# A change to a kernel

A Trainium2 kernel in raw Bass for eight cores. Each change is traced through the code before it is run; then its result is given, and at the end why.

## The inputs

From the reference program:

~~~python
kernel_name = 'mk_seq_postln_d1_jaxref_2048_18c506'
~~~

The reference program's inputs, by name, type and shape, before any split over the cores:

~~~text
L0_attn_x: float32 [2, 4096, 2048]
L0_attn_wq: float32 [2048, 2048]
L0_attn_wk: float32 [2048, 2048]
L0_attn_wv: float32 [2048, 2048]
L0_attn_wo: float32 [2048, 2048]
L0_attn_fq1_w: float32 [128, 128]
L0_attn_fq1_b: float32 [128]
L0_attn_fq2_w: float32 [128, 128]
L0_attn_fq2_b: float32 [128]
L0_attn_fk1_w: float32 [128, 128]
L0_attn_fk1_b: float32 [128]
L0_attn_fk2_w: float32 [128, 128]
L0_attn_fk2_b: float32 [128]
L0_attn_norm_w: float32 [128]
L0_ffn_W_g: float32 [8192, 2048]
L0_ffn_W_u: float32 [8192, 2048]
L0_ffn_W_d: float32 [2048, 8192]
~~~

## The kernel

This version passes the check below. Parts that the changes do not touch are left out, as marked.

~~~python
import contextlib
import numpy as np
import concourse.bass as bass
import concourse.mybir as mybir
from concourse.bass_utils import run_bass_kernel_spmd
F32 = mybir.dt.float32
BF16 = mybir.dt.bfloat16
AF = mybir.ActivationFunctionType
ALU = mybir.AluOpType
AX = mybir.AxisListType
H, DK, D, T, R, NCORE = 16, 128, 2048, 1024, 8192, 8
SCALE = float(DK) ** -0.5
G = 4
NCH = 8
OWN = 6
NT = G * NCH
MAGIC = 1.5 * 2.0 ** 23
NR = R // 128
RING = 5
PRING = 10
def jk(n, h):
    g, c = divmod(n, NCH)
    return 40 * g + (4 * c if c <= OWN else 32) + h
def jq(n, h):
    return jk(n, h) + 4
def nsu(g, i):
    return 13 * g + i
def build_nc():
    nc = bass.Bass("TRN2", target_bir_lowering=False)
    def din(name, shape):
        return nc.dram_tensor(name, shape, F32, kind="ExternalInput").ap()
# ... lines 32 to 42 left out
    out = nc.dram_tensor("out", [8, 128, D], F32, kind="ExternalOutput").ap()
    root = contextlib.ExitStack()
    with root:
        base = -(-nc.sbuf_base // 64) * 64
        def at(name, kib, ncols, dtype):
            return nc.alloc_sbuf_tensor_at(name, [128, ncols], dtype, offset=base + int(kib * 1024))
        PS = [root.enter_context(nc.psum_tensor(f"ps{i}", [128, 512], F32)) for i in range(8)]
        def sem(name):
            return root.enter_context(nc.semaphore(name))
        fT = [at(f"fT{i}", 0.25 * i, 128, BF16) for i in range(4)]
        mask4 = at("mask4", 1, 512, BF16)
        bc = at("bc", 2, 5, F32)
        eps5 = at("eps5", 2.0625, 1, F32)
        eps8 = at("eps8", 2.125, 1, F32)
        mag = at("mag", 2.1875, 1, F32)
        ssq = [at(f"ssq{i}", 2.25 + 0.0625 * i, 4, F32) for i in range(2)]
        srt = [at(f"srt{i}", 2.375 + 0.0625 * i, 4, F32) for i in range(2)]
        rst = [at(f"rst{i}", 2.5 + 0.0625 * i, 4, F32) for i in range(2)]
        st = [at(f"st{i}", 2.75 + 0.25 * i, 24, F32) for i in range(2)]
        mv = [at(f"mv{i}", 3.25 + 0.0625 * i, 2, F32) for i in range(2)]
        sd = [at(f"sd{i}", 3.375 + 0.0625 * i, 1, F32) for i in range(2)]
        rs = [at(f"rs{i}", 3.5 + 0.0625 * i, 1, F32) for i in range(2)]
# ... lines 65 to 71 left out
        nm = [at(f"nm{i}", 4.5 + 0.0625 * i, 1, F32) for i in range(2)]
        ox = at("ox", 6, 8 * 2048, BF16)
        oxv = ox[:, :].rearrange("p (t j c) -> p t j c", j=16, c=128)
# ... lines 75 to 88 left out
        iot = at("iot", 194, 512, F32)
# ... lines 90 to 94 left out
        wob = [at(f"wob{j}", wo_at[j // 4] + 4 * (j % 4), 2048, BF16) for j in range(H)]
        acc_at = [70, 78, 102, 110, 158, 134, 142, 150]
        acc = [at(f"acc{t}", acc_at[t], D, F32) for t in range(8)]
        tq = at("tq", 194, D, F32)
        qb = [at("qb0", 202, D, BF16), at("qb1", 166, D, BF16)]
# ... lines 100 to 109 left out
        c_dv = sem("c_dv")
        d_f = [sem(f"d_f{i}") for i in range(4)]
# ... lines 112 to 134 left out
        v_or = sem("v_or")
        d_ot = [sem(f"d_ot{s}") for s in range(2)]
        v_nw = sem("v_nw")
        d_wo = [sem(f"d_wo{j}") for j in range(H)]
        d_xr = [sem(f"d_xr{t}") for t in range(8)]
        p_wo = sem("p_wo")
        v_u = sem("v_u")
        v_st = sem("v_st")
        v_mv = sem("v_mv")
        a_sd = sem("a_sd")
        v_sm = sem("v_sm")
        v_y = sem("v_y")
        a_s2 = sem("a_s2")
        a_t = sem("a_t")
        v_cl = sem("v_cl")
        v_q = sem("v_q")
        d_xq = [sem(f"d_xq{t}") for t in range(8)]
        d_g = [sem(f"d_g{s}") for s in range(RING)]
        d_u = [sem(f"d_u{s}") for s in range(RING)]
# ... lines 154 to 163 left out
        v_n = sem("v_n")
        a_n = sem("a_n")
        d_out = sem("d_out")
        def ups(lo, hi):
            for rt in range(lo, hi):
                if rt < 3:
                    if rt == 0:
                        for half in range(2):
                            for r in range(3):
                                yield 3 * half + r, r, half
                    continue
                for half in range(2):
                    yield 2 * rt + half, rt, half
        def up_done(rt):
            return 3 + rt + 1 if rt < 3 else 2 * rt + 2
        block = root.enter_context(nc.Block())
        @block.tensor
        def _(e):
            def xq_(n, q):
                return xs[n % 3][q][:, :].rearrange("p (d t) -> p d t", t=512)
            def headchain(n, h, w, dsem, bank):
                g = n // NCH
                e.wait_ge(dsem[h], 16 * (g + 1))
                wv_ = w[h][:, :].rearrange("p (d e) -> p d e", e=128)
                for q in range(4):
                    e.wait_ge(d_x[n % 3][q], 16 * (n // 3 + 1))
                    for i in range(4):
                        dt = 4 * q + i
                        m = e.matmul(PS[bank][:, :], wv_[:, dt, :], xq_(n, q)[:, i, :],
                                     start=(dt == 0), stop=(dt == 15))
                m.then_inc(p_kq, 1)
            def K(n, h):
                if h >= 2:
                    e.wait_ge(v_kb, jk(n, h - 2) + 1)
                elif n > 0:
                    if n % NCH == 7 or n % NCH == 0:
                        e.wait_ge(v_kb, jq(n - 1, 2 + h) + 1)
                    else:
                        e.wait_ge(a_v, 4 * (n - 1) + 3 + h)
                headchain(n, h, wkb, d_wk, h % 2)
            def Q(n, h):
                if h >= 2:
                    e.wait_ge(v_kb, jq(n, h - 2) + 1)
                else:
                    e.wait_ge(a_v, 4 * n + 3 + h)
                headchain(n, h, wqb, d_wq, h % 2)
            def V(n, tt):
                g = n // NCH
                if tt >= 2:
                    e.wait_ge(a_v, 4 * n + tt - 1)
                else:
                    e.wait_ge(v_kb, jk(n, 2 + tt) + 1)
                for q in range(4):
                    e.wait_ge(d_wv[q], 16 * (g + 1))
                    wv_ = wvb[q][:, :].rearrange("p (d e) -> p d e", e=512)
                    for i in range(4):
                        dt = 4 * q + i
                        m = e.matmul(PS[tt % 2][:, :], xq_(n, q)[:, i, tt * 128:(tt + 1) * 128],
                                     wv_[:, i, :], start=(dt == 0), stop=(dt == 15))
                m.then_inc(p_v, 1)
            def F(j, which):
                e.wait_ge(v_kb, j + 1)
                if j > 0:
                    e.wait_ge(a_t1, j)
                e.matmul(PS[2][:, :], fT[which][:, :], kb[j % 3][:, :],
                         start=True, stop=True).then_inc(p_f1, 1)
                if j > 0:
                    e.wait_ge(v_pr, j)
                e.matmul(PS[3][:, :], fT[which + 1][:, :], kb[j % 3][:, :],
                         start=True, stop=True).then_inc(p_f2, 1)
            def SU(n, tiles, first):
                g = n // NCH
                s = n % 3
                for t in tiles:
                    for h in range(4):
                        m = e.matmul(PS[4 + g % 2][:, h * 128:(h + 1) * 128], ktv[s][:, h, t, :],
                                     vtv[s][:, t, h * 128:(h + 1) * 128],
                                     start=(first and t == 0 and h == 0), stop=(h == 3),
                                     skip_group_check=True)
                m.then_inc(p_su, 1)
            def SUchunk(n):
                g = n // NCH
                e.wait_ge(d_kt[n % 3], 16 * (n // 3 + 1))
                e.wait_ge(a_v, 4 * n + 4)
                if n % NCH == 0 and g >= 2:
                    e.wait_ge(a_sb, 8 * (g - 2) + 8)
                SU(n, range(4), n % NCH == 0)
            def SC(g, i):
                n = g * NCH + OWN + i // 4
                t, k = i % 4, 8 * g + i
                e.wait_ge(v_pr, jq(n, 3) + 1)
                if k > 0:
                    e.wait_ge(v_ms, k)
                for h in range(4):
                    m = e.matmul(PS[6][:, h * 128:(h + 1) * 128], kfv[n % 3][:, h, t, :],
                                 q2v[n % 2][:, h, t, :], start=(h == 0), stop=(h == 3))
                m.then_inc(p_sc, 1)
            def OU(g, i):
                n = g * NCH + OWN + i // 4
                t, k = i % 4, 8 * g + i
                e.wait_ge(v_ms, k + 1)
                e.wait_ge(a_sb, k + 1)
                e.wait_ge(a_v, 4 * n + 4)
                if k > 0:
                    e.wait_ge(v_or, k)
                for h in range(4):
                    o_ = PS[7][:, h * 128:(h + 1) * 128]
                    e.matmul(o_, ms[k % 2][:, h * 128:(h + 1) * 128],
                             vtv[n % 3][:, t, h * 128:(h + 1) * 128],
                             start=(h == 0), stop=False)
                    m = e.matmul(o_, q2v[n % 2][:, h, t, :], sbf[k % 2][:, h * 128:(h + 1) * 128],
                                 start=False, stop=(h == 3))
                m.then_inc(p_o, 1)
                if i < 7:
                    e.wait_ge(d_kt[n % 3], 16 * (n // 3 + 1))
                    SU(n, [t], False)
            for i in range(4):
                e.wait_ge(d_f[i], 16)
            for n in range(NT):
                g, c = divmod(n, NCH)
                K(n, 0)
                if n > 0 and (c == 7 or c == 0):
                    F(jq(n - 1, 3), 0)
                if c == 1 and g > 0:
# ... lines 288 to 295 left out
                F(jk(n, 1), 2)
                if c == 0 and g > 0:
                    OU(g - 1, 4)
                    SC(g - 1, 5)
                K(n, 3)
                F(jk(n, 2), 2)
                if 0 < c <= OWN:
                    SUchunk(n - 1)
                if c == 7:
                    OU(g, 0)
                    SC(g, 1)
                V(n, 0)
                F(jk(n, 3), 2)
                if c == 0 and g > 0:
# ... lines 310 to 314 left out
                    SC(g, 2)
                V(n, 2)
                if c == 0 and g > 0:
                    OU(g - 1, 6)
                    SC(g - 1, 7)
                V(n, 3)
                if c == 7:
                    OU(g, 2)
                    SC(g, 3)
                if c >= OWN:
                    Q(n, 0)
                    Q(n, 1)
                    F(jq(n, 0), 0)
                    if c == 7:
                        OU(g, 3)
                    Q(n, 2)
                    F(jq(n, 1), 0)
                    Q(n, 3)
                    F(jq(n, 2), 0)
            def wo_part(tt, os_, lo, hi):
                for jt in range(lo, hi):
                    e.wait_ge(d_wo[jt], 16)
                    m = e.matmul(PS[os_][:, :], oxv[:, tt, jt, :],
                                 wob[jt][:, os_ * 512:(os_ + 1) * 512],
                                 start=(jt == 0), stop=(jt == 15))
                if hi == 16:
                    m.then_inc(p_wo, 1)
            def wo_first(tt, os_):
                if tt > 0:
                    e.wait_ge(v_u, 4 * (tt - 1) + os_ + 1)
                e.wait_ge(v_nw, 16 + tt + 1)
                wo_part(tt, os_, 0, 12)
            def wo_last(tt):
                e.wait_ge(v_nw, 24 + tt + 1)
                for os_ in range(4):
                    wo_part(tt, os_, 12, 16)
            last = jq(NT - 1, 3)
            e.wait_ge(v_kb, last)
            wo_first(0, 0)
            F(last, 0)
# ... lines 355 to 367 left out
            for tt in range(1, 8):
                for os_ in range(4):
                    wo_first(tt, os_)
                    if tt == 1 and os_ == 1:
                        OU(3, 7)
                wo_last(tt)
            def up(k, rt, half):
                s = rt % RING
                if k < 6:
                    for t in range(4 * half, 4 * half + 4):
                        e.wait_ge(d_xq[t], 16)
                if k < 4:
                    e.wait_ge(v_u, 32)
                for ps, ring, sg_, dn, pd in ((k % 2, gb, a_gs, a_g, p_g), (2 + k % 2, ub, a_us, v_p, p_u)):
                    w_ = ring[s][:, :].rearrange("p (d r) -> p d r", r=128)
                    e.wait_ge(sg_, rt + 1)
                    if k >= 2:
                        e.wait_ge(dn, k - 1)
                    for dt in range(16):
                        m = e.matmul(PS[ps][:, :], w_[:, dt, :], oxv[:, 4 * half:4 * half + 4, dt, :],
                                     start=(dt == 0), stop=(dt == 15))
                    m.then_inc(pd, 1)
            def down(rg, os_, tt, i):
                if i >= 4:
                    e.wait_ge(v_a, i - 3)
                for r in range(8):
                    m = e.matmul(PS[4 + i % 4][:, :], pb[(8 * rg + r) % PRING][:, tt * 128:(tt + 1) * 128],
                                 dbv[os_][:, r, :], start=(r == 0), stop=(r == 7))
                m.then_inc(p_d, 1)
            def down_group(rg):
                e.wait_ge(v_p, up_done(8 * rg + 7))
                if rg == 0:
                    e.wait_ge(v_or, 32)
                for a in range(32):
                    os_, tt = (a // 8, a % 8) if rg < 7 else (a % 4, a // 4)
                    e.wait_ge(a_ds, 4 * rg + os_ + 1)
                    down(rg, os_, tt, 32 * rg + a)
# ... lines 405 to 412 left out
        def _(e):
            def evac(j, bank):
                e.wait_ge(p_kq, j + 1)
                if j >= 3:
                    e.wait_ge(p_f2, j - 2)
                e.tensor_copy(kb[j % 3][:, :], PS[bank][:, :]).then_inc(v_kb, 1)
            def product(j, b2, dst):
                e.wait_ge(p_f2, j + 1)
                e.wait_ge(a_t1, j + 1)
                e.scalar_tensor_tensor(dst, PS[3][:, :], bc[:, b2:b2 + 1], t1[j % 2][:, :],
                                       op0=ALU.add, op1=ALU.mult).then_inc(v_pr, 1)
            def kproduct(n, h):
                if h == 0 and n >= 3:
                    e.wait_ge(d_kt[n % 3], 16 * (n // 3))
                    if n % NCH in (1, 2):
                        e.wait_ge(p_sc, 8 * (n // NCH) - (4 if n % NCH == 1 else 0))
                product(jk(n, h), 3, kfm[n % 3][:, h * 512:(h + 1) * 512])
            def qproduct(n, h):
                g = n // NCH
                if h == 0 and g > 0:
                    e.wait_ge(p_o, 8 * (g - 1) + (4 if n % NCH == OWN else 8))
                product(jq(n, h), 1, q2[n % 2][:, h * 512:(h + 1) * 512])
            def mask(g, i):
                k = 8 * g + i
                e.wait_ge(p_sc, k + 1)
                if k >= 2:
                    e.wait_ge(p_o, k - 1)
                e.tensor_tensor(ms[k % 2][:, :], PS[6][:, :], mask4[:, :], op=ALU.mult).then_inc(v_ms, 1)
            def sums(g, i):
                k = 8 * g + i
                e.wait_ge(a_sq, k + 1)
                e.reduce_sum(ssq[k % 2][:, :], sq[:, :].rearrange("p (h e) -> p h e", e=128),
                             axis=AX.X).then_inc(v_sq, 1)
            def scale(g, i):
                k = 8 * g + i
                e.wait_ge(a_sr, k + 1)
                e.reciprocal(rst[k % 2][:, :], srt[k % 2][:, :]).then_inc(v_rs, 1)
                e.wait_ge(v_rs, k + 1)
                if k >= 2:
                    e.wait_ge(d_ot[k % 2], 16 * (k // 2))
                e.tensor_tensor(orm[k % 2][:, :].rearrange("p (h e) -> p h e", e=128),
                                PS[7][:, :].rearrange("p (h e) -> p h e", e=128),
                                rst[k % 2][:, :].unsqueeze(2).to_broadcast([128, 4, 128]),
                                op=ALU.mult).then_inc(v_or, 1)
            def normw(g, i):
                k = 8 * g + i
                o_ = oxv[:, i, 4 * g:4 * g + 4, :]
                e.wait_ge(d_ot[k % 2], 16 * (k // 2 + 1))
                e.tensor_scalar(o_, o_, bc[:, 4:5], None, op0=ALU.mult).then_inc(v_nw, 1)
            e.wait_ge(c_po, 1)
            e.tensor_scalar(mask4[:, :], iot[:, :], 0.0, None, op0=ALU.is_ge).then_inc(c_dv, 1)
            e.wait_ge(d_c, 16)
            e.tensor_scalar(bc[:, 0:1], bc[:, 0:1], SCALE, None, op0=ALU.mult).then_inc(c_dv, 1)
            e.wait_ge(c_dv, 2)
            for n in range(NT):
                g, c = divmod(n, NCH)
                evac(jk(n, 0), 0)
                if n > 0 and (c == 7 or c == 0):
                    qproduct(n - 1, 3)
                if c == 1 and g > 0:
                    normw(g - 1, 6)
                    sums(g - 1, 7)
                evac(jk(n, 1), 1)
                if c == 1 and g > 0:
                    scale(g - 1, 7)
                kproduct(n, 0)
                if c == 7:
                    mask(g, 0)
                if c == 0 and g > 0:
                    mask(g - 1, 4)
                    normw(g - 1, 3)
                evac(jk(n, 2), 0)
                kproduct(n, 1)
                if c == 1 and g > 0:
                    normw(g - 1, 7)
                if c == 0 and g > 0:
                    sums(g - 1, 4)
                    mask(g - 1, 5)
                evac(jk(n, 3), 1)
                if c == 0 and g > 0:
                    scale(g - 1, 4)
                kproduct(n, 2)
                if c == 7:
                    sums(g, 0)
                    mask(g, 1)
                kproduct(n, 3)
                if c == 7:
                    scale(g, 0)
                if c == 0 and g > 0:
                    normw(g - 1, 4)
                    sums(g - 1, 5)
                    mask(g - 1, 6)
                    scale(g - 1, 5)
                if c == 7:
                    sums(g, 1)
                    mask(g, 2)
                    scale(g, 1)
                    normw(g, 0)
                if c == 0 and g > 0:
                    normw(g - 1, 5)
                    sums(g - 1, 6)
                    mask(g - 1, 7)
                    scale(g - 1, 6)
                if c == 7:
                    sums(g, 2)
                    mask(g, 3)
                    scale(g, 2)
                    normw(g, 1)
                if c >= OWN:
                    evac(jq(n, 0), 0)
                    evac(jq(n, 1), 1)
                    qproduct(n, 0)
                    if c == 7:
                        sums(g, 3)
                    evac(jq(n, 2), 0)
                    if c == 7:
                        scale(g, 3)
                        normw(g, 2)
                    qproduct(n, 1)
                    evac(jq(n, 3), 1)
                    qproduct(n, 2)
            def resid(tt, os_):
                i = 4 * tt + os_
                r = tt % 2
                u_ = acc[tt][:, os_ * 512:(os_ + 1) * 512]
                e.wait_ge(p_wo, i + 1)
                if os_ == 0:
                    e.wait_ge(d_xr[tt], 16)
                e.tensor_tensor(u_, PS[os_][:, :], u_, op=ALU.add).then_inc(v_u, 1)
                e.wait_ge(v_u, i + 1)
                if tt >= 2 and os_ == 0:
                    e.wait_ge(v_mv, tt - 1)
                e.bn_stats(st[r][:, os_ * 6:(os_ + 1) * 6], u_).then_inc(v_st, 1)
            SM = 5
            def stats(tt):
                r = tt % 2
                e.wait_ge(v_st, 4 * tt + 4)
                if tt >= 2:
                    e.wait_ge(a_sd, tt - 1)
                e.bn_aggr(mv[r][:, :], st[r][:, :]).then_inc(v_mv, 1)
            def quant1(tt):
                r = tt % 2
                b = SM * tt
                e.wait_ge(a_sd, tt + 1)
                e.reciprocal(rs[r][:, :], sd[r][:, :]).then_inc(v_sm, 1)
                e.wait_ge(v_sm, b + 1)
                e.tensor_scalar(acc[tt][:, :], acc[tt][:, :], mv[r][:, 0:1], rs[r][:, :],
                                op0=ALU.subtract, op1=ALU.mult).then_inc(v_y, 1)
                if tt >= 2:
                    e.wait_ge(a_s2, tt - 1)
                e.tensor_scalar(vy[r][:, :], mv[r][:, 1:2], rs[r][:, :], rs[r][:, :],
                                op0=ALU.mult, op1=ALU.mult).then_inc(v_sm, 1)
                e.wait_ge(v_y, tt + 1)
                e.reduce_max(am[r][:, :], acc[tt][:, :], axis=AX.X,
                             apply_absolute_value=True).then_inc(v_sm, 1)
                e.wait_ge(v_sm, b + 3)
                e.reciprocal(ra[r][:, :], am[r][:, :]).then_inc(v_sm, 1)
                e.wait_ge(v_sm, b + 4)
                if tt >= 2:
                    e.wait_ge(a_t, tt - 1)
                e.tensor_scalar(qs[r][:, :], ra[r][:, :], 127.0, None, op0=ALU.mult).then_inc(v_sm, 1)
            def quant2(tt):
                r = tt % 2
                e.wait_ge(a_s2, tt + 1)
                e.reciprocal(rs2[r][:, :], sd2[r][:, :]).then_inc(v_cl, 1)
                e.wait_ge(v_cl, 3 * tt + 1)
                e.tensor_scalar(ds_[r][:, :], am[r][:, :], rs2[r][:, :], 1.0 / 127.0,
                                op0=ALU.mult, op1=ALU.mult).then_inc(v_cl, 1)
                e.wait_ge(a_t, tt + 1)
                e.tensor_scalar(tq[:, :], tq[:, :], MAGIC - 128.0, MAGIC + 127.0,
                                op0=ALU.max, op1=ALU.min).then_inc(v_cl, 1)
                e.wait_ge(v_cl, 3 * tt + 3)
                if tt >= 2:
                    e.wait_ge(d_xq[tt - 2], 16)
                e.tensor_scalar(qb[r][:, :], tq[:, :], MAGIC, ds_[r][:, :],
                                op0=ALU.subtract, op1=ALU.mult).then_inc(v_q, 1)
            qproduct(NT - 1, 3)
            mask(3, 4)
            normw(3, 3)
            sums(3, 4)
            mask(3, 5)
            scale(3, 4)
            sums(3, 5)
            mask(3, 6)
            scale(3, 5)
            normw(3, 4)
            for os_ in range(4):
                resid(0, os_)
            sums(3, 6)
            mask(3, 7)
            scale(3, 6)
            normw(3, 5)
            stats(0)
            sums(3, 7)
            scale(3, 7)
            normw(3, 6)
            quant1(0)
            normw(3, 7)
            for tt in range(1, 8):
                for os_ in range(2):
                    resid(tt, os_)
                quant2(tt - 1)
                for os_ in range(2, 4):
                    resid(tt, os_)
                stats(tt)
                quant1(tt)
            quant2(7)
            def mul(k, rt, half):
                s = rt % PRING
                e.wait_ge(p_u, k + 1)
                e.wait_ge(a_g, k + 1)
                if rt >= PRING and half == 0:
                    e.wait_ge(p_d, 32 * ((rt - PRING) // 8 + 1))
                e.tensor_tensor(pb[s][:, half * 512:(half + 1) * 512], PS[2 + k % 2][:, :],
                                sg[k % 2][:, :], op=ALU.mult).then_inc(v_p, 1)
            def add(rg, os_, tt, i):
                o_ = acc[tt][:, os_ * 512:(os_ + 1) * 512]
                e.wait_ge(p_d, i + 1)
                e.tensor_tensor(o_, PS[4 + i % 4][:, :], o_, op=ALU.add).then_inc(v_a, 1)
            e.wait_ge(p_wo, 32)
            for rg in range(8):
                for k, rt, half in ups(8 * rg + (1 if rg > 0 else 0), 8 * rg + 8):
                    mul(k, rt, half)
                if rg < 7:
                    for k, rt, half in ups(8 * rg + 8, 8 * rg + 9):
                        mul(k, rt, half)
                if rg == 0:
                    e.wait_ge(a_t, 8)
                else:
                    e.wait_ge(v_a, 32 * rg)
                for a in range(32):
                    os_, tt = (a // 8, a % 8) if rg < 7 else (a % 4, a // 4)
                    add(rg, os_, tt, 32 * rg + a)
                    if rg == 7:
                        e.wait_ge(v_a, 32 * rg + a + 1)
                        if tt >= 2 and os_ == 0:
                            e.wait_ge(v_n, 7 * (tt - 2) + 5)
                        e.bn_stats(st[tt % 2][:, os_ * 6:(os_ + 1) * 6],
                                   acc[tt][:, os_ * 512:(os_ + 1) * 512]).then_inc(v_n, 1)
                        if os_ == 3:
                            r = tt % 2
                            b = 7 * tt
                            e.wait_ge(v_n, b + 4)
                            if tt >= 2:
                                e.wait_ge(a_n, 2 * (tt - 2) + 1)
                            e.bn_aggr(mv[r][:, :], st[r][:, :]).then_inc(v_n, 1)
                            e.wait_ge(a_n, 2 * tt + 1)
                            e.reciprocal(rs[r][:, :], sd[r][:, :]).then_inc(v_n, 1)
                            e.wait_ge(v_n, b + 6)
                            e.scalar_tensor_tensor(nm[r][:, :], mv[r][:, 0:1], -1.0, rs[r][:, :],
                                                   op0=ALU.mult, op1=ALU.mult).then_inc(v_n, 1)
        @block.scalar
        def _(e):
            def bias1(j, b1, scale):
                e.wait_ge(p_f1, j + 1)
                if j >= 2:
                    e.wait_ge(v_pr, j - 1)
                e.activation(t1[j % 2][:, :], PS[2][:, :], AF.Identity, bias=bc[:, b1:b1 + 1],
                             scale=scale).then_inc(a_t1, 1)
            def kbias(n, h):
                bias1(jk(n, h), 2, 1.0)
            def qbias(n, h):
                bias1(jq(n, h), 0, SCALE)
            def vevac(n, tt):
                e.wait_ge(p_v, 4 * n + tt + 1)
                if tt == 0 and n >= 3:
# ... lines 679 to 684 left out
                    else:
                        e.wait_ge(p_o, 8 * g + 8)
                e.copy(vtm[n % 3][:, tt * 512:(tt + 1) * 512], PS[tt % 2][:, :]).then_inc(a_v, 1)
            def cast(g, i):
                k = 8 * g + i
                e.wait_ge(p_su, nsu(g, 6 + i))
                if k >= 2:
                    e.wait_ge(p_o, k - 1)
                e.copy(sbf[k % 2][:, :], PS[4 + g % 2][:, :]).then_inc(a_sb, 1)
            def square(g, i):
                k = 8 * g + i
                e.wait_ge(p_o, k + 1)
                if k > 0:
                    e.wait_ge(v_sq, k)
                e.activation(sq[:, :], PS[7][:, :], AF.Square).then_inc(a_sq, 1)
            def roots(g, i):
                k = 8 * g + i
                e.wait_ge(v_sq, k + 1)
                if k >= 2:
                    e.wait_ge(v_rs, k - 1)
                e.activation(srt[k % 2][:, :], ssq[k % 2][:, :], AF.Sqrt, bias=eps5[:, :],
                             scale=1.0 / DK).then_inc(a_sr, 1)
            def o_tail(g, i):
                square(g, i)
                roots(g, i)
                if i < 7:
                    cast(g, i + 1)
            e.wait_ge(c_po, 4)
            e.wait_ge(c_dv, 2)
            for n in range(NT):
                g, c = divmod(n, NCH)
                if n > 0 and (c == 7 or c == 0):
                    qbias(n - 1, 3)
                if c == 1 and g > 0:
                    o_tail(g - 1, 7)
# ... lines 720 to 749 left out
            o_tail(3, 5)
            o_tail(3, 6)
            def dev(tt):
                r = tt % 2
                e.wait_ge(v_mv, tt + 1)
                e.activation(sd[r][:, :], mv[r][:, 1:2], AF.Sqrt, bias=eps5[:, :]).then_inc(a_sd, 1)
            def dev2(tt):
                r = tt % 2
                e.wait_ge(v_sm, 5 * tt + 2)
                if tt >= 2:
                    e.wait_ge(v_cl, 3 * (tt - 2) + 1)
                e.activation(sd2[r][:, :], vy[r][:, :], AF.Sqrt, bias=eps8[:, :]).then_inc(a_s2, 1)
                e.wait_ge(v_sm, 5 * tt + 5)
                if tt > 0:
                    e.wait_ge(v_q, tt)
                e.activation(tq[:, :], acc[tt][:, :], AF.Identity, bias=mag[:, :],
                             scale=qs[r][:, :]).then_inc(a_t, 1)
            def signs(rt):
                s = rt % RING
                e.wait_ge(d_g[s], 16 * (rt // RING + 1))
                e.sign(gb[s][:, :], gb[s][:, :]).then_inc(a_gs, 1)
                e.wait_ge(d_u[s], 16 * (rt // RING + 1))
                e.sign(ub[s][:, :], ub[s][:, :]).then_inc(a_us, 1)
            def dsigns(k):
                e.wait_ge(d_d[k % 4], 16 * (k // 4 + 1))
                e.sign(db[k % 4][:, :], db[k % 4][:, :]).then_inc(a_ds, 1)
            dev(0)
            o_tail(3, 7)
            dev2(0)
            for tt in range(1, 8):
                dev(tt)
                dev2(tt)
                if tt in (4, 5):
                    signs(tt - 4)
            def silu(k):
                e.wait_ge(p_g, k + 1)
                if k >= 2:
                    e.wait_ge(v_p, k - 1)
                e.activation(sg[k % 2][:, :], PS[k % 2][:, :], AF.Silu).then_inc(a_g, 1)
            signs(2)
            for k in range(2 * NR):
                silu(k)
                if k % 2 == 1:
                    rt = (k - 1) // 2 + 3
                    if rt < NR:
                        signs(rt)
                    if (k // 2) % 2 == 0:
                        dsigns(k // 4)
            for tt in range(8):
                r = tt % 2
                e.wait_ge(v_n, 7 * tt + 5)
                e.activation(sd[r][:, :], mv[r][:, 1:2], AF.Sqrt, bias=eps5[:, :]).then_inc(a_n, 1)
                e.wait_ge(v_n, 7 * tt + 7)
                e.activation(acc[tt][:, :], acc[tt][:, :], AF.Identity, bias=nm[r][:, :],
                             scale=rs[r][:, :]).then_inc(a_n, 1)
        @block.gpsimd
        def _(e):
            def load(dst, src, sem_):
                e.dma_start(out=dst, in_=src).then_inc(sem_, 16)
            def xload(n):
                if n >= 3:
                    m = n - 3
                    if m % NCH >= OWN:
                        e.wait_ge(p_kq, jq(m, 3) + 1)
                    else:
                        e.wait_ge(p_v, 4 * m + 4)
                for q in range(4):
                    load(xs[n % 3][q][:, :], xT[n % NCH, q], d_x[n % 3][q])
            def kload(g, h):
                if g > 0:
                    e.wait_ge(p_kq, jk(8 * g - 1, h) + 1)
                load(wkb[h][:, :], wk[4 * g + h], d_wk[h])
            def qload(g):
                for h in range(4):
                    if g > 0:
                        e.wait_ge(p_kq, jq(8 * g - 1, h) + 1)
                    load(wqb[h][:, :], wq[4 * g + h], d_wq[h])
            def vload(g):
                if g > 0:
                    e.wait_ge(p_v, 4 * (8 * g - 1) + 4)
                for q in range(4):
                    load(wvb[q][:, :], wv[g, q], d_wv[q])
# ... lines 832 to 855 left out
            def woload(j):
                load(wob[j][:, :], wo[j], d_wo[j])
# ... lines 858 to 878 left out
            for s in range(2):
                e.wait_ge(d_ot[s], 256)
            e.wait_ge(v_or, 32)
            def guload(rt):
                s = rt % RING
                if rt >= RING:
                    o = rt - RING
                    k = 3 + o if o < 3 else 2 * o + 1
                    e.wait_ge(p_u, k + 1)
                load(gb[s][:, :], wg[rt], d_g[s])
                load(ub[s][:, :], wu[rt], d_u[s])
            def dload(k):
                rg, os_ = divmod(k, 4)
                if rg > 0:
                    e.wait_ge(p_d, 32 * (rg - 1) + 8 * (os_ + 1))
                load(db[os_][:, :], wd[rg, os_], d_d[os_])
# ... lines 895 to 900 left out
            dload(1)
            e.wait_ge(v_q, 8)
            dload(2)
            dload(3)
            for rt in range(5, NR):
                guload(rt)
                rg, r = divmod(rt, 8)
                if rg > 0 and r >= 4:
                    dload(4 * rg + r - 4)
            for tt in range(8):
                e.wait_ge(a_n, 2 * tt + 2)
                e.dma_start(out=out[tt], in_=acc[tt][:, :]).then_inc(d_out, 16)
            e.wait_ge(d_out, 128)
        @block.sync
        def _(e):
            def ktr(n):
                e.wait_ge(v_pr, jk(n, 3) + 1)
                if n >= 3:
                    g, c = divmod(n - 3, NCH)
                    if c < OWN:
                        e.wait_ge(p_su, nsu(g, c) + 1)
                    else:
                        e.wait_ge(p_su, nsu(g, 10 if c == OWN else 13))
                e.dma_start_transpose(out=ktm[n % 3][:, :].rearrange("p (b d) -> p b d", d=128),
                                      in_=kfm[n % 3][:, :]).then_inc(d_kt[n % 3], 16)
            def otr(g, i):
                k = 8 * g + i
                e.wait_ge(v_or, k + 1)
                e.dma_start_transpose(out=oxv[:, i, 4 * g:4 * g + 4, :],
                                      in_=orm[k % 2][:, :]).then_inc(d_ot[k % 2], 16)
            for n in range(NT):
                g, c = divmod(n, NCH)
                if c == 1 and g > 0:
                    otr(g - 1, 7)
                if c == 0 and g > 0:
                    otr(g - 1, 4)
                ktr(n)
                if c == 0 and g > 0:
                    otr(g - 1, 5)
                    otr(g - 1, 6)
                if c == 7:
                    for i in range(4):
                        otr(g, i)
            for i in range(4, 8):
                otr(3, i)
            for tt in range(8):
                e.wait_ge(v_q, tt + 1)
                e.wait_ge(p_wo, 4 * tt + 4)
                e.dma_start_transpose(out=oxv[:, tt, :, :], in_=qb[tt % 2][:, :]).then_inc(d_xq[tt], 16)
    return nc
_NC_CACHE = None
def kernel(L0_attn_x, L0_attn_wq, L0_attn_wk, L0_attn_wv, L0_attn_wo,
           L0_attn_fq1_w, L0_attn_fq1_b, L0_attn_fq2_w, L0_attn_fq2_b,
           L0_attn_fk1_w, L0_attn_fk1_b, L0_attn_fk2_w, L0_attn_fk2_b,
           L0_attn_norm_w, L0_ffn_W_g, L0_ffn_W_u, L0_ffn_W_d):
    def a32(a):
        return np.asarray(a, dtype=np.float32)
    def lay(a):
        return np.ascontiguousarray(a)
    def heads(w):
        w = a32(w)
        n = w.shape[0] // 128
        return lay(w.reshape(n, 128, 16, 128).transpose(0, 3, 2, 1)).reshape(n, 128, 2048)
    def quarters(w):
        w = a32(w)
        n = w.shape[0] // 512
        return lay(w.reshape(n, 512, 4, 4, 128).transpose(0, 2, 4, 3, 1)).reshape(n, 4, 128, 2048)
    x = a32(L0_attn_x)
    wd = a32(L0_ffn_W_d)
    ws = {
        "wk": heads(L0_attn_wk), "wq": heads(L0_attn_wq), "wv": quarters(L0_attn_wv),
        "wo": lay(a32(L0_attn_wo).T).reshape(H, 128, D),
        "wg": heads(L0_ffn_W_g), "wu": heads(L0_ffn_W_u),
        "wd": lay(wd.reshape(4, 512, 8, 8, 128).transpose(2, 0, 4, 3, 1)).reshape(8, 4, 128, 4096),
        "fw": lay(np.stack([a32(a).T for a in (L0_attn_fq1_w, L0_attn_fq2_w,
                                               L0_attn_fk1_w, L0_attn_fk2_w)])),
        "cols": lay(np.stack([a32(a) for a in (L0_attn_fq1_b, L0_attn_fq2_b, L0_attn_fk1_b,
                                               L0_attn_fk2_b, L0_attn_norm_w)], axis=1)),
    }
    in_maps = []
    for c in range(NCORE):
        b, q = c // 4, c % 4
        n = T * (q + 1)
        xkv = np.zeros((4 * T, D), dtype=np.float32)
        xkv[4 * T - n:] = x[b, :n]
        m = {"xT": quarters(xkv), "xr": lay(x[b, q * T:(q + 1) * T]).reshape(8, 128, D)}
        m.update(ws)
        in_maps.append(m)
    global _NC_CACHE
    if _NC_CACHE is None:
        _NC_CACHE = build_nc()
    res = run_bass_kernel_spmd(_NC_CACHE, in_maps, core_ids=list(range(NCORE)))
    outa = np.empty((2, 4096, D), dtype=np.float32)
    for c in range(NCORE):
        b, q = c // 4, c % 4
        outa[b, q * T:(q + 1) * T] = res.results[c]["out"].reshape(T, D)
    return outa
~~~

## The check

Each version is built for the chip and then run in the instruction-level simulator with its race detector on. The run must end, and the outputs must be finite and agree with the reference within bounds. A version can fail by a data race, a semaphore race, a deadlock, NaN or inf, wrong values, a read of memory that it has not written, or a refusal by the build. The simulator fills memory that was never written with NaN and refuses most reads of bytes that still belong to an earlier tile. The race detector takes semaphore waits and drains, with what follows from them, as order. Queue order serves between TensorE's matmuls and transposes, except in the row-tile case below; on another engine it does not order a compute instruction's write after an earlier compute instruction's read, whatever the distance. It also counts as data races, when nothing orders them, two engines on one PSUM bank and 32-partition quadrant, reads included; two matmuls from different row tiles of one tiling mode into one bank and quadrant; and two Pool instructions in which different Q7 cores both read or both write the same 16 partitions, the cores being counted from each operand's start partition. A wait on an engine's compute instruction covers its earlier compute instructions. Most reads of SBUF or PSUM bytes last written under another tensor's name are refused, padding included.

## Change 1, to the kernel above

~~~diff
--- before.py
+++ after.py
@@ -16,6 +16,7 @@
 NT = G * NCH
 MAGIC = 1.5 * 2.0 ** 23
 NR = R // 128
+XPE = 4
 RING = 5
 PRING = 10
 def jk(n, h):
@@ -52,6 +53,7 @@
         fT = [at(f"fT{i}", 0.25 * i, 128, BF16) for i in range(4)]
         mask4 = at("mask4", 1, 512, BF16)
         bc = at("bc", 2, 5, F32)
+        ident = at("ident", 4.75, 128, BF16)
         eps5 = at("eps5", 2.0625, 1, F32)
         eps8 = at("eps8", 2.125, 1, F32)
         mag = at("mag", 2.1875, 1, F32)
@@ -144,6 +146,9 @@
         a_sd = sem("a_sd")
         v_sm = sem("v_sm")
         v_y = sem("v_y")
+        a_y = sem("a_y")
+        p_xt = sem("p_xt")
+        e_xt = [sem(f"e_xt{i}") for i in range(2)]
         a_s2 = sem("a_s2")
         a_t = sem("a_t")
         v_cl = sem("v_cl")
@@ -222,6 +227,9 @@
                                      wv_[:, i, :], start=(dt == 0), stop=(dt == 15))
                 m.then_inc(p_v, 1)
             def F(j, which):
+                if j == jk(0, 0) or j == jq(OWN, 0):
+                    e.wait_ge(d_f[which], 16)
+                    e.wait_ge(d_f[which + 1], 16)
                 e.wait_ge(v_kb, j + 1)
                 if j > 0:
                     e.wait_ge(a_t1, j)
@@ -277,8 +285,6 @@
                 if i < 7:
                     e.wait_ge(d_kt[n % 3], 16 * (n // 3 + 1))
                     SU(n, [t], False)
-            for i in range(4):
-                e.wait_ge(d_f[i], 16)
             for n in range(NT):
                 g, c = divmod(n, NCH)
                 K(n, 0)
@@ -299,8 +305,6 @@
                     SC(g - 1, 5)
                 K(n, 3)
                 F(jk(n, 2), 2)
-                if 0 < c <= OWN:
-                    SUchunk(n - 1)
                 if c == 7:
                     OU(g, 0)
                     SC(g, 1)
@@ -318,6 +322,8 @@
                     OU(g - 1, 6)
                     SC(g - 1, 7)
                 V(n, 3)
+                if 0 < c <= OWN:
+                    SUchunk(n - 1)
                 if c == 7:
                     OU(g, 2)
                     SC(g, 3)
@@ -333,7 +339,8 @@
                     F(jq(n, 2), 0)
             def wo_part(tt, os_, lo, hi):
                 for jt in range(lo, hi):
-                    e.wait_ge(d_wo[jt], 16)
+                    if tt == 0 and os_ == 0:
+                        e.wait_ge(v_nw, jt + 1)
                     m = e.matmul(PS[os_][:, :], oxv[:, tt, jt, :],
                                  wob[jt][:, os_ * 512:(os_ + 1) * 512],
                                  start=(jt == 0), stop=(jt == 15))
@@ -342,10 +349,24 @@
             def wo_first(tt, os_):
                 if tt > 0:
                     e.wait_ge(v_u, 4 * (tt - 1) + os_ + 1)
-                e.wait_ge(v_nw, 16 + tt + 1)
+                if os_ == 0:
+                    e.wait_ge(d_ot[tt % 2], 16 * ((16 + tt) // 2 + 1))
                 wo_part(tt, os_, 0, 12)
+            def xtr(tt):
+                e.wait_ge(c_dv, 3)
+                e.wait_ge(v_q, tt + 1)
+                if tt == XPE:
+                    e.wait_ge(v_or, 32)
+                for b in range(4):
+                    if tt > XPE:
+                        e.wait_ge(e_xt[b // 2], 2 * (tt - 1 - XPE) + b % 2 + 1)
+                    for j in range(4 * b, 4 * b + 4):
+                        m = e.matmul(PS[4 + b][:, (j % 4) * 128:(j % 4 + 1) * 128],
+                                     qb[tt % 2][:, j * 128:(j + 1) * 128], ident[:, :],
+                                     start=(j % 4 == 0), stop=(j % 4 == 3))
+                    m.then_inc(p_xt, 1)
             def wo_last(tt):
-                e.wait_ge(v_nw, 24 + tt + 1)
+                e.wait_ge(d_ot[tt % 2], 16 * ((24 + tt) // 2 + 1))
                 for os_ in range(4):
                     wo_part(tt, os_, 12, 16)
             last = jq(NT - 1, 3)
@@ -371,16 +392,22 @@
                     if tt == 1 and os_ == 1:
                         OU(3, 7)
                 wo_last(tt)
+                if tt > XPE:
+                    xtr(tt - 1)
             def up(k, rt, half):
                 s = rt % RING
-                if k < 6:
-                    for t in range(4 * half, 4 * half + 4):
+                if k == 0:
+                    for t in range(4):
                         e.wait_ge(d_xq[t], 16)
-                if k < 4:
-                    e.wait_ge(v_u, 32)
+                if k == 3:
+                    xtr(7)
+                    for i in range(2):
+                        e.wait_ge(e_xt[i], 2 * (8 - XPE))
                 for ps, ring, sg_, dn, pd in ((k % 2, gb, a_gs, a_g, p_g), (2 + k % 2, ub, a_us, v_p, p_u)):
                     w_ = ring[s][:, :].rearrange("p (d r) -> p d r", r=128)
                     e.wait_ge(sg_, rt + 1)
+                    if k < 2:
+                        e.wait_ge(v_u, 28 + ps + 1)
                     if k >= 2:
                         e.wait_ge(dn, k - 1)
                     for dt in range(16):
@@ -454,23 +481,21 @@
                                 PS[7][:, :].rearrange("p (h e) -> p h e", e=128),
                                 rst[k % 2][:, :].unsqueeze(2).to_broadcast([128, 4, 128]),
                                 op=ALU.mult).then_inc(v_or, 1)
-            def normw(g, i):
-                k = 8 * g + i
-                o_ = oxv[:, i, 4 * g:4 * g + 4, :]
-                e.wait_ge(d_ot[k % 2], 16 * (k // 2 + 1))
-                e.tensor_scalar(o_, o_, bc[:, 4:5], None, op0=ALU.mult).then_inc(v_nw, 1)
+            def wscale(j):
+                e.wait_ge(d_wo[j], 16)
+                e.tensor_scalar(wob[j][:, :], wob[j][:, :], bc[:, 4:5], None, op0=ALU.mult).then_inc(v_nw, 1)
             e.wait_ge(c_po, 1)
             e.tensor_scalar(mask4[:, :], iot[:, :], 0.0, None, op0=ALU.is_ge).then_inc(c_dv, 1)
+            e.tensor_scalar(ident[:, :], iot[:, 0:128], 0.0, None, op0=ALU.is_equal).then_inc(c_dv, 1)
             e.wait_ge(d_c, 16)
             e.tensor_scalar(bc[:, 0:1], bc[:, 0:1], SCALE, None, op0=ALU.mult).then_inc(c_dv, 1)
-            e.wait_ge(c_dv, 2)
+            e.wait_ge(c_dv, 3)
             for n in range(NT):
                 g, c = divmod(n, NCH)
                 evac(jk(n, 0), 0)
                 if n > 0 and (c == 7 or c == 0):
                     qproduct(n - 1, 3)
                 if c == 1 and g > 0:
-                    normw(g - 1, 6)
                     sums(g - 1, 7)
                 evac(jk(n, 1), 1)
                 if c == 1 and g > 0:
@@ -480,11 +505,8 @@
                     mask(g, 0)
                 if c == 0 and g > 0:
                     mask(g - 1, 4)
-                    normw(g - 1, 3)
                 evac(jk(n, 2), 0)
                 kproduct(n, 1)
-                if c == 1 and g > 0:
-                    normw(g - 1, 7)
                 if c == 0 and g > 0:
                     sums(g - 1, 4)
                     mask(g - 1, 5)
@@ -499,7 +521,6 @@
                 if c == 7:
                     scale(g, 0)
                 if c == 0 and g > 0:
-                    normw(g - 1, 4)
                     sums(g - 1, 5)
                     mask(g - 1, 6)
                     scale(g - 1, 5)
@@ -507,9 +528,7 @@
                     sums(g, 1)
                     mask(g, 2)
                     scale(g, 1)
-                    normw(g, 0)
-                if c == 0 and g > 0:
-                    normw(g - 1, 5)
+                if c == 0 and g > 0:
                     sums(g - 1, 6)
                     mask(g - 1, 7)
                     scale(g - 1, 6)
@@ -517,7 +536,6 @@
                     sums(g, 2)
                     mask(g, 3)
                     scale(g, 2)
-                    normw(g, 1)
                 if c >= OWN:
                     evac(jq(n, 0), 0)
                     evac(jq(n, 1), 1)
@@ -527,9 +545,14 @@
                     evac(jq(n, 2), 0)
                     if c == 7:
                         scale(g, 3)
-                        normw(g, 2)
                     qproduct(n, 1)
+                    if n == NT - 1:
+                        for j in range(4):
+                            wscale(j)
                     evac(jq(n, 3), 1)
+                    if n == NT - 1:
+                        for j in range(4, 8):
+                            wscale(j)
                     qproduct(n, 2)
             def resid(tt, os_):
                 i = 4 * tt + os_
@@ -554,15 +577,17 @@
                 r = tt % 2
                 b = SM * tt
                 e.wait_ge(a_sd, tt + 1)
+                if tt >= 2:
+                    e.wait_ge(a_y, tt - 1)
                 e.reciprocal(rs[r][:, :], sd[r][:, :]).then_inc(v_sm, 1)
                 e.wait_ge(v_sm, b + 1)
-                e.tensor_scalar(acc[tt][:, :], acc[tt][:, :], mv[r][:, 0:1], rs[r][:, :],
-                                op0=ALU.subtract, op1=ALU.mult).then_inc(v_y, 1)
+                e.scalar_tensor_tensor(nm[r][:, :], mv[r][:, 0:1], -1.0, rs[r][:, :],
+                                       op0=ALU.mult, op1=ALU.mult).then_inc(v_y, 1)
                 if tt >= 2:
                     e.wait_ge(a_s2, tt - 1)
                 e.tensor_scalar(vy[r][:, :], mv[r][:, 1:2], rs[r][:, :], rs[r][:, :],
                                 op0=ALU.mult, op1=ALU.mult).then_inc(v_sm, 1)
-                e.wait_ge(v_y, tt + 1)
+                e.wait_ge(a_y, tt + 1)
                 e.reduce_max(am[r][:, :], acc[tt][:, :], axis=AX.X,
                              apply_absolute_value=True).then_inc(v_sm, 1)
                 e.wait_ge(v_sm, b + 3)
@@ -571,6 +596,11 @@
                 if tt >= 2:
                     e.wait_ge(a_t, tt - 1)
                 e.tensor_scalar(qs[r][:, :], ra[r][:, :], 127.0, None, op0=ALU.mult).then_inc(v_sm, 1)
+            def xcopy(tt):
+                if tt >= XPE:
+                    for b in range(2, 4):
+                        e.wait_ge(p_xt, 4 * (tt - XPE) + b + 1)
+                        e.tensor_copy(oxv[:, tt, 4 * b:4 * b + 4, :], PS[4 + b][:, :]).then_inc(e_xt[1], 1)
             def quant2(tt):
                 r = tt % 2
                 e.wait_ge(a_s2, tt + 1)
@@ -582,41 +612,47 @@
                 e.tensor_scalar(tq[:, :], tq[:, :], MAGIC - 128.0, MAGIC + 127.0,
                                 op0=ALU.max, op1=ALU.min).then_inc(v_cl, 1)
                 e.wait_ge(v_cl, 3 * tt + 3)
-                if tt >= 2:
+                if tt >= 2 and tt - 2 < XPE:
                     e.wait_ge(d_xq[tt - 2], 16)
+                elif tt >= 2:
+                    e.wait_ge(p_xt, 4 * (tt - 2 - XPE) + 4)
                 e.tensor_scalar(qb[r][:, :], tq[:, :], MAGIC, ds_[r][:, :],
                                 op0=ALU.subtract, op1=ALU.mult).then_inc(v_q, 1)
             qproduct(NT - 1, 3)
+            for j in range(8, 12):
+                wscale(j)
             mask(3, 4)
-            normw(3, 3)
             sums(3, 4)
             mask(3, 5)
             scale(3, 4)
             sums(3, 5)
             mask(3, 6)
             scale(3, 5)
-            normw(3, 4)
+            for j in range(12, 16):
+                wscale(j)
             for os_ in range(4):
                 resid(0, os_)
             sums(3, 6)
             mask(3, 7)
             scale(3, 6)
-            normw(3, 5)
             stats(0)
             sums(3, 7)
             scale(3, 7)
-            normw(3, 6)
             quant1(0)
-            normw(3, 7)
             for tt in range(1, 8):
                 for os_ in range(2):
                     resid(tt, os_)
-                quant2(tt - 1)
+                if tt < 7:
+                    quant2(tt - 1)
                 for os_ in range(2, 4):
                     resid(tt, os_)
+                if tt == 7:
+                    quant2(6)
+                xcopy(tt - 1)
                 stats(tt)
                 quant1(tt)
             quant2(7)
+            xcopy(7)
             def mul(k, rt, half):
                 s = rt % PRING
                 e.wait_ge(p_u, k + 1)
@@ -661,6 +697,9 @@
                             e.wait_ge(v_n, b + 6)
                             e.scalar_tensor_tensor(nm[r][:, :], mv[r][:, 0:1], -1.0, rs[r][:, :],
                                                    op0=ALU.mult, op1=ALU.mult).then_inc(v_n, 1)
+                            if tt == 7:
+                                e.tensor_scalar(acc[7][:, 0:1024], acc[7][:, 0:1024], mv[r][:, 0:1],
+                                                rs[r][:, :], op0=ALU.subtract, op1=ALU.mult).then_inc(v_n, 1)
         @block.scalar
         def _(e):
             def bias1(j, b1, scale):
@@ -710,7 +749,7 @@
                 if i < 7:
                     cast(g, i + 1)
             e.wait_ge(c_po, 4)
-            e.wait_ge(c_dv, 2)
+            e.wait_ge(c_dv, 3)
             for n in range(NT):
                 g, c = divmod(n, NCH)
                 if n > 0 and (c == 7 or c == 0):
@@ -753,6 +792,11 @@
                 r = tt % 2
                 e.wait_ge(v_mv, tt + 1)
                 e.activation(sd[r][:, :], mv[r][:, 1:2], AF.Sqrt, bias=eps5[:, :]).then_inc(a_sd, 1)
+            def yrow(tt):
+                r = tt % 2
+                e.wait_ge(v_y, tt + 1)
+                e.activation(acc[tt][:, :], acc[tt][:, :], AF.Identity, bias=nm[r][:, :],
+                             scale=rs[r][:, :]).then_inc(a_y, 1)
             def dev2(tt):
                 r = tt % 2
                 e.wait_ge(v_sm, 5 * tt + 2)
@@ -770,15 +814,23 @@
                 e.sign(gb[s][:, :], gb[s][:, :]).then_inc(a_gs, 1)
                 e.wait_ge(d_u[s], 16 * (rt // RING + 1))
                 e.sign(ub[s][:, :], ub[s][:, :]).then_inc(a_us, 1)
+            def xcopy(tt):
+                if tt >= XPE:
+                    for b in range(2):
+                        e.wait_ge(p_xt, 4 * (tt - XPE) + b + 1)
+                        e.copy(oxv[:, tt, 4 * b:4 * b + 4, :], PS[4 + b][:, :]).then_inc(e_xt[0], 1)
             def dsigns(k):
                 e.wait_ge(d_d[k % 4], 16 * (k // 4 + 1))
                 e.sign(db[k % 4][:, :], db[k % 4][:, :]).then_inc(a_ds, 1)
             dev(0)
             o_tail(3, 7)
+            yrow(0)
             dev2(0)
             for tt in range(1, 8):
                 dev(tt)
+                yrow(tt)
                 dev2(tt)
+                xcopy(tt - 1)
                 if tt in (4, 5):
                     signs(tt - 4)
             def silu(k):
@@ -786,6 +838,7 @@
                 if k >= 2:
                     e.wait_ge(v_p, k - 1)
                 e.activation(sg[k % 2][:, :], PS[k % 2][:, :], AF.Silu).then_inc(a_g, 1)
+            xcopy(7)
             signs(2)
             for k in range(2 * NR):
                 silu(k)
@@ -800,7 +853,8 @@
                 e.wait_ge(v_n, 7 * tt + 5)
                 e.activation(sd[r][:, :], mv[r][:, 1:2], AF.Sqrt, bias=eps5[:, :]).then_inc(a_n, 1)
                 e.wait_ge(v_n, 7 * tt + 7)
-                e.activation(acc[tt][:, :], acc[tt][:, :], AF.Identity, bias=nm[r][:, :],
+                lo = 0 if tt < 7 else 1024
+                e.activation(acc[tt][:, lo:], acc[tt][:, lo:], AF.Identity, bias=nm[r][:, :],
                              scale=rs[r][:, :]).then_inc(a_n, 1)
         @block.gpsimd
         def _(e):
@@ -907,10 +961,6 @@
                 rg, r = divmod(rt, 8)
                 if rg > 0 and r >= 4:
                     dload(4 * rg + r - 4)
-            for tt in range(8):
-                e.wait_ge(a_n, 2 * tt + 2)
-                e.dma_start(out=out[tt], in_=acc[tt][:, :]).then_inc(d_out, 16)
-            e.wait_ge(d_out, 128)
         @block.sync
         def _(e):
             def ktr(n):
@@ -943,10 +993,18 @@
                         otr(g, i)
             for i in range(4, 8):
                 otr(3, i)
-            for tt in range(8):
+            for tt in range(XPE):
                 e.wait_ge(v_q, tt + 1)
                 e.wait_ge(p_wo, 4 * tt + 4)
                 e.dma_start_transpose(out=oxv[:, tt, :, :], in_=qb[tt % 2][:, :]).then_inc(d_xq[tt], 16)
+            for tt in range(7):
+                e.wait_ge(a_n, 2 * tt + 2)
+                e.dma_start(out=out[tt], in_=acc[tt][:, :]).then_inc(d_out, 16)
+            e.wait_ge(v_n, 57)
+            e.dma_start(out=out[7][:, 0:1024], in_=acc[7][:, 0:1024]).then_inc(d_out, 16)
+            e.wait_ge(a_n, 16)
+            e.dma_start(out=out[7][:, 1024:2048], in_=acc[7][:, 1024:2048]).then_inc(d_out, 16)
+            e.wait_ge(d_out, 144)
     return nc
 _NC_CACHE = None
 def kernel(L0_attn_x, L0_attn_wq, L0_attn_wk, L0_attn_wv, L0_attn_wo,
~~~

### Trace

1. The diff, in order.
 - `XPE = 4` is new. `ident` is 128 bf16 columns at 4.75 KiB. New semaphores are `a_y`, `p_xt` and `e_xt[0..1]`.
 - `F` takes over the `d_f` waits, split by first use. The PE prologue loses its four.
 - `SUchunk(n - 1)` moves from after `F(jk(n, 2), 2)` to after `V(n, 3)`.
 - `wo_part` drops `d_wo` and, for tile 0 and bank 0, waits `v_nw >= jt + 1`. `wo_first` and `wo_last` wait `d_ot` instead of `v_nw`.
 - `xtr` (PE transposes of `qb` into PS[4..7]) is new. `up` gets changed waits.
 - DVE: `normw` goes. `wscale(j)` scales `wob[j]` in place and increments `v_nw`. `ident` is built, and `c_dv` now ends at 3.
 - DVE: `quant1` makes `nm`, and ScalarE's `yrow` normalises `acc`. `xcopy` exists on both engines. `quant2` waits change, and tile 7 of the final norm is split.
 - Output DMAs move from gpsimd to sync. Sync transposes only tiles 0..3.

2. `ident`: 4.75 KiB plus 256 B ends at 5.0 KiB. `nm1` begins at 4.5625 and `ox` at 6, so the printed neighbours do not touch it. The `iot` read follows `e.wait_ge(c_po, 1)`, the wait that already served `mask4`. `xtr` waits `c_dv >= 3`, and the third increment is the last of the three on DVE. Any wait on `c_dv` inside the gpsimd lines left out is unseen.

3. `F` and `d_f`. The first K index is `jk(0,0)` = 0, with `which` 2, so `d_f[2]` and `d_f[3]` are waited. The first Q index is `jq(6,0)` = 24 + 4 = 28, with `which` 0, so `d_f[0]` and `d_f[1]` are waited. Later F calls follow on the same in-order PE queue. Closed.

4. `SUchunk` move. For n = 1 it runs chunk 0 after `V(1, 3)`; for n = 6 it runs chunk 5 before `Q(6, 0)`. Does anything ahead of it on PE need its `p_su`? `ktr(n)` needs the p_su of chunk n-3, which was issued two trips earlier. `vevac`'s wait is partly left out. On the printed lines no cycle appears.

5. `v_nw`, first trips. The new increments come only from `wscale`, sixteen in all. Within the loop at n = NT-1 = 31, `wscale(0..3)` stands after `qproduct(n, 1)` and `wscale(4..7)` after `evac(jq(n, 3), 1)`. After the loop come `qproduct(NT - 1, 3)` and then `for j in range(8, 12): wscale(j)`. So before `qproduct(31, 3)` has executed, `v_nw` can reach 8 and no more.

6. The consumer. PE after its loop runs, in this order: `e.wait_ge(v_kb, last)`, `wo_first(0, 0)`, `F(last, 0)`. These lines are printed contiguously and the diff leaves them alone. `wo_first(0, 0)` waits `d_ot[0] >= 16 * (16 // 2 + 1)` = 144, then calls `wo_part(0, 0, 0, 12)`. With tt and os_ both 0, jt = 0 waits for 1, jt = 7 waits for 8, jt = 8 waits for 9, and jt = 11 waits for 12.

7. Can `v_nw` reach 9 while PE stands at jt = 8? The next DVE instruction that blocks is `qproduct(31, 3)`, which is `product(jq(31, 3), 1, ...)`. Here `jk(31,3)` = 120 + 32 + 3 = 155 and `jq(31,3)` = 159 = `last`. `product` begins `e.wait_ge(p_f2, j + 1)`, that is, p_f2 >= 160.

8. Who brings `p_f2` to 160? Only `F` increments it, once per call. There are 32 * 4 = 128 K indices and 4 * 2 * 4 = 32 Q indices, 160 in all, 0 to 159. `F` takes them in order, each waiting `v_kb >= j + 1`. The one for 159 is `F(last, 0)`, which stands after `wo_first(0, 0)` on PE. So p_f2 is 159 while PE is held at jt = 8.

9. Could the queue go round it? The Trainium skill's TensorE page says only LDWEIGHTS is pulled ahead, and matmuls stay in program order. The PSUM page calls the VectorE queue strict FIFO. A wait in PE's stream holds the later `F(last, 0)`, and DVE's wait on p_f2 holds `wscale(8)`. The cycle is:
 - PE at `v_nw >= 9` needs `wscale(8)`.
 - `wscale(8)` needs `qproduct(31, 3)` to pass.
 - `qproduct(31, 3)` needs `F(last, 0)`, which is behind PE's wait.
 No other engine increments either semaphore in printed code, and sixteen `v_nw` increments are exactly what the consumer counts.

10. Did the old form have the same cycle? It waited `v_nw >= 17` there. By then 24 `normw` calls of groups 0..2 and three of group 3 (`normw(3, 0)` to `normw(3, 2)`) preceded `qproduct(31, 3)`, so 27 were available. The new counter is behind where the old one was ahead. That settles the difference.

11. Remaining places.
 - `xtr(4)` runs at tt = 5 after `wo_last(5)`, so the `ox` tile 4 reads precede the copies into it. PS[4..7] are written after `v_or >= 32`, and `e_xt` counts 2 per tile on each side, ending at 8.
 - The matmul's output goes to fp32 PSUM, with `qb` as bf16 stationary and `ident` as moving: out = qb.T @ I, a legal transpose.
 - `yrow(tt)` waits `v_y`, DVE's `reduce_max` waits `a_y`, and `rs` reuse waits `a_y >= tt - 1`.
 - Final norm tile 7: `v_n` reaches 7 * 8 = 56, plus 1 is 57, matching `e.wait_ge(v_n, 57)`. `d_out` totals 7 + 2 = 9 DMAs, 144. The DVE half reads `rs` and `nm` in different columns from ScalarE's half. It needs `rs`, whose completion was waited at `v_n >= b + 6`.
 None of these comes before the stop found above.

12. Weighing. The cycle of steps 5 to 9 depends on no timing: every schedule brings PE to jt = 8 with `v_nw` at most 8, and DVE to p_f2 >= 160 with 159. Nothing earlier in the printed lines shows a race or a refusal. The forecast is that the run stops at the end of the attention loop, with PE on `v_nw` and DVE on `p_f2`.

Verdict before the run: it deadlocks (chance of passing: 2 in 100).

### Result

The version deadlocked.

~~~text
DeadlockException: Deadlock detected!
simulate(): machine quiescent with 5 timeline(s) still parked — deadlock:
  Core 0: DVE waits for PE, PE waits for DVE.
  Core 0: DVE is stuck at I-17478 (EventSemaphore, just before kernel.py:449): p_f2 (Sem134) is 159 and must be >= 160. PE I-8282 (Matmult, kernel.py:240) would add 1, but comes 12 instructions after I-8270, where PE is stuck.
  Core 0: PE is stuck at I-8270 (EventSemaphore, just before kernel.py:344): v_nw (Sem154) is 8 and must be >= 9. DVE I-17482 (TensorScalarPtr, kernel.py:486) would add 1, but comes 4 instructions after I-17478, where DVE is stuck; 7 more instructions would add to it.
  Core 0: SP is stuck at I-21535 (EventSemaphore, just before kernel.py:979): v_or (Sem151) is 28 and must be >= 29. DVE I-17501 (TensorTensor, kernel.py:480) would add 1, but comes 23 instructions after I-17478, where DVE is stuck; 3 more instructions would add to it.
  Core 0: PL is stuck at I-21127 (EventSemaphore, just before kernel.py:862): p_o (Sem146) is 28 and must be >= 32. PE I-8325 (Matmult, kernel.py:282) would add 1, but comes 55 instructions after I-8270, where PE is stuck; 3 more instructions would add to it.
  Core 0: ACT is stuck at I-19994 (EventSemaphore, just before kernel.py:709): p_f1 (Sem133) is 159 and must be >= 160. PE I-8280 (Matmult, kernel.py:236) would add 1, but comes 10 instructions after I-8270, where PE is stuck.
~~~

## Trying a fix

Steps 5 to 9 found it: PE I-8270 needs v_nw 9, DVE I-17478 needs p_f2 160. The scales 8..11 must precede qproduct(NT - 1, 3). The same slip: up(2) needs silu(0) and signs(2), both behind ScalarE's xcopy(7), yet xtr(7) follows up(2); it must come first.

~~~diff
--- before.py
+++ after.py
@@ -400,6 +400,7 @@
                     for t in range(4):
                         e.wait_ge(d_xq[t], 16)
+                if k == 2:
+                    xtr(7)
                 if k == 3:
-                    xtr(7)
                     for i in range(2):
                         e.wait_ge(e_xt[i], 2 * (8 - XPE))
@@ -619,7 +620,7 @@
                 e.tensor_scalar(qb[r][:, :], tq[:, :], MAGIC, ds_[r][:, :],
                                 op0=ALU.subtract, op1=ALU.mult).then_inc(v_q, 1)
-            qproduct(NT - 1, 3)
             for j in range(8, 12):
                 wscale(j)
+            qproduct(NT - 1, 3)
             mask(3, 4)
             sums(3, 4)
~~~

Twelve increments of v_nw now precede the p_f2 wait, and the kernel before the change already waited for d_wo 0 to 11 ahead of F(last, 0), so those loads cannot need it. xtr(7) before up(2) frees both xcopy(7) calls. The risk is in left-out PE lines: wo_last(0) needs v_nw 13 to 16, behind scale(3, 5), so it likely has to follow OU(3, 5) and SC(3, 6). Resid's place after scale(3, 5) suggests that it does. Chance of passing: 80 in 100.

The patched version passed the check.

The pass confirms that both waits are met and that the rest of the program ends with right values in the simulator; the patched version was not run on a chip. It bears out the guess about where `wo_last(0)` stands in left-out lines. The patch cures the first fault. The `xtr(7)` hunk was not tested alone, so only the code shows its need.

## Why change 1 failed

The deciding rule is that a wait must not stand ahead of the instruction that unblocks its producer. It comes from the code and from the queue order on the Trainium skill's pages: matmuls stay in order and VectorE is FIFO. Before the change, `normw` calls already issued covered the first wait. For tile 7, a transpose on the sync queue filled `oxv`, so neither ScalarE nor DVE waited there for a later PE instruction.

A chip would hang too: these are semaphore waits that nothing can satisfy, which the Trainium skill's hang page lists as a cause.

The trace in hindsight. Steps 5 to 8 decided it, and the message matches their counts. Step 11 is false where it says "The DVE half reads `rs` and `nm`": that `tensor_scalar` reads `mv[r][:, 0:1]` and `rs`, not `nm`. Step 11 also says "ending at 8", true of the count as written, but missed that in this version `xcopy(7)` and `up` at k = 2 block each other, so `e_xt` would stay at 6 (not run); in the patched version both `e_xt` semaphores reach 8. Step 10 recounts correctly, 27 against 17. Step 4 (`vevac`) and step 2 (gpsimd waits on `c_dv`) leaned on left-out lines; the pass of the patched version, which keeps both, settles them for the simulator.

To carry over. When a change swaps which instruction raises a counter, count how many increments precede the producer's next blocking wait, and compare that with what the consumer needs before it issues the instruction that unblocks the producer. Repeat the count for every added copy-out whose producer is issued inside a later loop.
